# A change to a kernel

A Trainium2 kernel in raw Bass. Each change is traced through the code before it is run; then its result is given, and at the end why.

## The inputs

From the reference program:

~~~python
kernel_name = 'mk_cond_resid_d2_seqx_r4_ea204d'
_drawn_inputs = setup_inputs
def setup_inputs(seed: int=0):
    np.random.seed(seed)
    _w = jnp.asarray
    def _rec_inputs():
        import jax
        import jax.numpy as jnp
        _rk = jax.random.key(seed)
        x = -0.000125 + 0.9999 * jax.random.normal(jax.random.fold_in(_rk, 1), (16, 256, 512), jnp.float32)
        _lenS = 256 - jax.random.randint(jax.random.fold_in(_rk, 7), (16,), 0, max(1, 256 // 4) + 1, jnp.int32)
        _lenS2 = 256 - jax.random.randint(jax.random.fold_in(_rk, 8), (16,), 0, max(1, 256 // 4) + 1, jnp.int32)
        cond_2048 = 0.000782532 + 0.100527 * jax.random.normal(jax.random.fold_in(_rk, 11), (16, 512), jnp.float32)
        return (x, cond_2048)
    x, cond_2048 = _rec_inputs()
    def _L0_cond_setup():
        import jax, jax.numpy as jnp
        import numpy as np
        key = jax.random.key(seed)
        k1, k2 = jax.random.split(key)
        B, T, C, K = (4, 1024, 512, 4)
        x = jax.random.normal(k1, (B, T, C), dtype=jnp.float32)
        w = jax.random.normal(k2, (K, 1, C), dtype=jnp.float32) * 0.1
        return {'x': x, 'w': w}
    _L0_cond_all = _L0_cond_setup()
    _L0_cond_in = {k: v for k, v in _L0_cond_all.items() if k in ()}
    del _L0_cond_all
    def _L1_cond_setup():
        import jax, jax.numpy as jnp
        import numpy as np
        B, T, D = (16, 128, 512)
        key = jax.random.key(seed)
        k0, k1, k2, k3 = jax.random.split(key, 4)
        scale = 1.0 / np.sqrt(D)
        return {'initial_state': jax.random.normal(k0, (B, D), jnp.float32), 'inputs': jax.random.normal(k1, (B, T, D), jnp.float32), 'W_ih': jax.random.normal(k2, (D, 3 * D), jnp.float32) * scale, 'W_hh': jax.random.normal(k3, (D, 3 * D), jnp.float32) * scale, 'b_ih': jnp.zeros((3 * D,), jnp.float32), 'b_hh': jnp.zeros((3 * D,), jnp.float32)}
    _L1_cond_all = _L1_cond_setup()
    _L1_cond_in = {k: v for k, v in _L1_cond_all.items() if k in ('W_ih', 'W_hh', 'b_ih', 'b_hh')}
    del _L1_cond_all
    return {'x': x, 'cond_2048': cond_2048, 'L1_cond_W_ih': _L1_cond_in['W_ih'], 'L1_cond_W_hh': _L1_cond_in['W_hh'], 'L1_cond_b_ih': _L1_cond_in['b_ih'], 'L1_cond_b_hh': _L1_cond_in['b_hh']}
def setup_inputs(seed=0):
    import zlib
    import numpy as np
    out = dict(_drawn_inputs(seed))
    spreads = {'L1_cond_b_ih': (0.0, 0.1), 'L1_cond_b_hh': (0.0, 0.1)}
    factors = {}
    for name, (base, spread) in spreads.items():
        noise = np.random.default_rng([zlib.crc32(name.encode()), seed]).standard_normal(out[name].shape)
        drawn = base * np.exp(spread * noise) if base else spread * noise
        out[name] = jnp.asarray(drawn.astype(out[name].dtype))
    for name, factor in factors.items():
        out[name] = (out[name] * factor).astype(out[name].dtype)
    return out
~~~

## The kernel

This version passes the check below.

~~~python
import concourse.bass as bass
from concourse import mybir
from contextlib import ExitStack
F32 = mybir.dt.float32
BF16 = mybir.dt.bfloat16
ALU = mybir.AluOpType
ACT = mybir.ActivationFunctionType
P = 128
J, C, D = 4, 4, 32
B, T, F = 16, 256, 512
K = 16
CB = C * B
H = 2
CH = C // H
HB = CH * B
G = 2 * CH
TB = 16
NB = T // TB
BANDED = range(1, C)
NQ = P // G
W2 = 2 * TB
LONG = [(a, min(a + W2, T)) for a in range(W2 + TB, T, W2)]
KEEP = 144
LAP = K - 1 + W2
QT = 4
NT = TB // QT
TAPS = 3 * K
FEW = 4
WARM = 6
LATE = 22
IDLE = {0: 5, 1: 3}
M2 = T // 2
RZ, IN, END = CH * D, 3 * CH * D, 4 * CH * D
Q = 3
THIN = 245
STORES = [(n * TB, (n + 1) * TB) for n in range(NB - 1)] + [(T - 16, T - 8), (T - 8, T - 2), (T - 2, T - 1)]
def build(nc, x, cond, w_ih, w_hh, b_ih, b_hh, out):
    assert J * D == P
    ctx = ExitStack()
    with ctx:
        def sb(name, shape, dt=F32):
            return ctx.enter_context(nc.sbuf_tensor(name, shape, dt))
        def pb(name, n=512):
            return ctx.enter_context(nc.psum_tensor(name, [P, n], F32))
        def sem(name):
            return ctx.enter_context(nc.semaphore(name))
        def halves(name):
            return [sem(f"{name}{f}") for f in range(H)]
        x1 = sb("x1", [P, C, KEEP * B])
        xs = sb("xs", [P, C, TB * B])
        xw = {c: sb(f"xw{c}", [P, NQ, 2, B]) for c in BANDED}
        tz = {c: sb(f"tz{c}", [P, NQ, G * K]) for c in BANDED}
        xb = [sb(f"xb{k}", [P, C, LAP * B]) for k in range(2)]
        cpad = sb("cpad", [P, C, TAPS])
        eye = sb("eye", [P, P])
        wih = sb("wih", [P, C, 3 * C, P])
        whh = sb("whh", [P, C, 4 * F])
        cnd = sb("cnd", [P, C, B])
        bih = sb("bih", [P, 3 * C])
        bhh = sb("bhh", [P, 3 * C])
        bcol = sb("bcol", [P, H, 4, CH])
        bc = sb("bc", [P, H, END])
        pre = sb("pre", [P, B])
        zeros = sb("zeros", [P, 512], BF16)
        gt = sb("gt", [P, H, G, D])
        gn = sb("gn", [P, 2, 2, H, CH, B, 2])
        rz = sb("rz", [P, H, 2, HB, 2])
        an = sb("an", [P, H, HB, 2])
        zcp = sb("zcp", [P, H, 2 * CH, B, 2])
        nzh = sb("nzh", [P, H, 2 * CH, B, 2])
        hp = sb("hp", [P, 2, 2 * C + 1, B, 2])
        pg = [[pb(f"pg{q}{f}") for f in range(H)] for q in range(Q)]
        pcv = [pb(f"pcv{q}") for q in range(2)]
        scratch = nc.dram_tensor("taps", (P, C, TAPS), F32)
        s_cnd = sem("s_cnd")
        s_small = sem("s_small")
        s_xs = sem("s_xs")
        s_wih = [sem(f"s_wih{c}") for c in range(C)]
        s_whh = [sem(f"s_whh{c}") for c in range(C)]
        s_whn = sem("s_whn")
        s_xw = {c: sem(f"s_xw{c}") for c in BANDED}
        s_xe = sem("s_xe")
        s_early = sem("s_early")
        s_xb = [[sem(f"s_xb{k}{c}") for c in range(C)] for k in range(len(LONG))]
        s_scr = sem("s_scr")
        s_tz = {c: sem(f"s_tz{c}") for c in BANDED}
        s_out = [sem(f"s_out{k}") for k in range(len(STORES))]
        s_zero = sem("s_zero")
        s_clear = sem("s_clear")
        s_cp = sem("s_cp")
        s_band = sem("s_band")
        s_bits = sem("s_bits")
        s_bcol = sem("s_bcol")
        s_bc = sem("s_bc")
        s_first = sem("s_first")
        s_eye = sem("s_eye")
        s_dg = sem("s_dg")
        s_c3 = sem("s_c3")
        s_ev = sem("s_ev")
        s_long = sem("s_long")
        s_cv = sem("s_cv")
        s_x1 = sem("s_x1")
        s_seed = halves("s_seed")
        s_gi = halves("s_gi")
        s_tin = halves("s_tin")
        s_gh = halves("s_gh")
        s_trz = halves("s_trz")
        s_tn = halves("s_tn")
        s_rz = halves("s_rz")
        s_zc = halves("s_zc")
        s_zh = halves("s_zh")
        s_an = halves("s_an")
        s_n = halves("s_n")
        s_h = halves("s_h")
        s_o = sem("s_o")
        s_last = sem("s_last")
        s_fin = halves("s_fin")
        block = ctx.enter_context(nc.Block())
        def h_of(t, c):
            return hp[:, (t + 1) % 2, 1:, :, 1].rearrange("p (c u) b -> p u c b", u=2)[:, 0, c]
        def diagonal(lag):
            return xb[0][:, :, :].rearrange("p c n -> p (c n)")[:, lag * P:(lag + 1) * P]
        def chunks(a):
            return a.rearrange("p (c b) -> p c b", b=B)
        def x1_of(c, a, b):
            return x1[:, c, a % KEEP * B:(a % KEEP + b - a) * B]
        def window(k):
            return xb[k % 2]
        def products(t):
            def until(t):
                n = C * (t + 1) if t <= THIN else C * (THIN + 1) + (C - 1) * (t - THIN)
                return 2 * H * C + min(n, H * C * (M2 - 2))
            return range(until(t - 1), until(t))
        def inputs(t):
            return range(t + 2, min(t + 3, T))
        def share(total, steps, t):
            a, b = steps
            return range(total * min(max(t - a, 0), b - a) // (b - a), total * min(max(t + 1 - a, 0), b - a) // (b - a))
        ROUNDS = {1: 4, 2: 6, 3: 9}
        TURNED = {1: (5, 7), 2: (7, 9), 3: (10, 12)}
        EARLY = (1, 12)
        SPANS = [(a - W2 - 4, a - 4) for a, _ in LONG]
        BAND = {1: 0, 2: 2, 3: 4}
        WINDOWS = {1: (1, 3), 2: (3, 5), 3: (5, 7)}
        PIECES = 4
        FIRST = [(lag, c) for lag in range(FEW) for c in range(C - 1)]
        REST = [(lag, c) for lag in range(K) for c in range(C - 1)]
        TAPPED = [(pair, lag) for pair in range(C // 2) for lag in range(K)]
        LEFT, WHOLE, RIGHT = 0, 1, 2
        LONGS = 3 * len(TAPPED)
        def arriving(k, c):
            at = SPANS[k][0] + K * (c // 2) - 3 * (c % 2)
            return (at - 3, at - 1) if k == c == 0 else (at - 6, at - 2)
        @block.sync
        def _(sp):
            def band(c, g):
                if c == BANDED[0] and g == 0:
                    sp.wait_ge(s_scr, 16)
                    sp.wait_ge(s_band, len(BANDED))
                sp.dma_start(tz[c][W2 * g:W2 * (g + 1), :, g * K:(g + 1) * K],
                             bass.AP(scratch, (g * C + c) * TAPS, [[1, W2], [G * C * TAPS, NQ], [1, K]])
                             ).then_inc(s_tz[c], 16)
            def load(c, q):
                i, g = divmod(q, G)
                sp.dma_start(xw[c][W2 * g:W2 * (g + 1), :, i, :],
                             x[:, c, TB * i * B:(TB * i + W2) * B].rearrange("(p e) (w b) -> e w p b", e=G, b=B)[g]
                             ).then_inc(s_xw[c], 16)
            def load_long(k, c, i):
                a, b = LONG[k]
                if i == c == k == 0:
                    sp.wait_ge(s_c3, 1)
                if i == c == 0 and k == 1:
                    sp.wait_ge(s_early, K)
                if i == 0 and k >= 2:
                    sp.wait_ge(s_long, LONGS * (k - 2) + 3 * K * (c // 2 + 1))
                n = (K - 1 + b - a) * B
                at, to = n * i // PIECES, n * (i + 1) // PIECES
                first = (a - K + 1) * B
                sp.dma_start(window(k)[:, c, at:to], x[:, c, first + at:first + to]).then_inc(s_xb[k][c], 16)
            def store(k, c):
                a, b = STORES[k]
                sp.wait_ge(s_o, b)
                sp.dma_start(out[:, c, a * B:b * B], x1_of(c, a, b)).then_inc(s_out[k], 16)
            sp.dma_start(cnd[:, :, :], cond).then_inc(s_cnd, 16)
            sp.dma_start(xs[:, :, :], x[:, :, 0:TB * B]).then_inc(s_xs, 16)
            for c in range(C):
                sp.dma_start(wih[:, c, :, :], w_ih[:, c, :, :]).then_inc(s_wih[c], 16)
            for c in range(C):
                sp.dma_start(whh[:, c, F:], w_hh[:, c, :]).then_inc(s_whh[c], 16)
            sp.wait_ge(s_whh[C - 2], 16)
            sp.dma_start(xb[1][:, 0, :], x[:, 0, B:(W2 + TB) * B]).then_inc(s_xe, 16)
            for t in range(T):
                sp.wait_ge(s_h[0], t + 1)
                for c in BANDED:
                    if t == BAND[c]:
                        for g in range(G):
                            band(c, g)
                    for q in share(2 * G, WINDOWS[c], t):
                        load(c, q)
                for k in range(len(LONG)):
                    for c in range(C):
                        for i in share(PIECES, arriving(k, c), t):
                            load_long(k, c, i)
                for k, (a, b) in enumerate(STORES[:NB - 1]):
                    for c in share(C, (b, b + C), t):
                        store(k, c)
                for k, (a, b) in enumerate(STORES[NB - 1:-1], NB - 1):
                    if b == t:
                        sp.wait_ge(s_o, b)
                        sp.dma_start(out[:, :, a * B:b * B], x1_of(slice(None), a, b)).then_inc(s_out[k], 16)
            a, b = STORES[-1]
            sp.wait_ge(s_o, b)
            sp.dma_start(out[:, :, a * B:b * B], x1_of(slice(None), a, b)).then_inc(s_out[len(STORES) - 1], 16)
            sp.wait_ge(s_o, T)
            sp.dma_start(out[:, 0:CH, (T - 1) * B:], x1_of(slice(0, CH), T - 1, T)).then_inc(s_fin[0], 16)
            sp.wait_ge(s_last, 1)
            sp.dma_start(out[:, CH:, (T - 1) * B:], x1_of(slice(CH, C), T - 1, T)).then_inc(s_fin[1], 16)
            for k in range(len(STORES)):
                sp.wait_ge(s_out[k], 16 * (C if k < NB - 1 else 1))
            for f in range(H):
                sp.wait_ge(s_fin[f], 16)
        @block.gpsimd
        def _(pool):
            pool.memset(cpad[:, :, :], 0.0).then_inc(s_cp, 1)
            pool.memset(eye[:, :], 1.0).then_inc(s_eye, 1)
            pool.wait_ge(s_eye, 1)
            pool.affine_select(eye[:, :], eye[:, :], [[-1, P]], ALU.is_equal, 0.0, base=0,
                               channel_multiplier=1).then_inc(s_eye, 1)
            pool.wait_ge(s_cnd, 16)
            pool.wait_ge(s_cp, 1)
            pool.tensor_copy(cpad[:, :, K:2 * K], cnd[:, :, :]).then_inc(s_cp, 1)
            pool.wait_ge(s_cp, 2)
            pool.tensor_scalar(cpad[:, :, 2 * K - 1:2 * K], cpad[:, :, 2 * K - 1:2 * K], 1.0, None,
                               ALU.add).then_inc(s_cp, 1)
            pool.memset(an[:, :, :, :], 0.0).then_inc(s_zero, 1)
            pool.memset(rz[:, :, :, :, :], 0.0).then_inc(s_zero, 1)
            pool.memset(zcp[:, :, :, :, :], 0.0).then_inc(s_zero, 1)
            pool.memset(nzh[:, :, :, :, :], 0.0).then_inc(s_zero, 1)
            pool.wait_ge(s_bc, H)
            for c in BANDED:
                pool.memset(tz[c][:, :, :], 0.0).then_inc(s_band, 1)
            def add_out(t):
                for f in range(H):
                    pool.wait_ge(s_h[f], t + 2)
                o = x1_of(slice(None), t, t + 1)
                pool.tensor_tensor(o, o, h_of(t, slice(None)), ALU.add).then_inc(s_o, 1)
            for t in range(T):
                for f in range(H):
                    pool.wait_ge(s_rz[f], t + 1)
                    pool.wait_ge(s_h[f], t + 1)
                    pool.tensor_tensor(nzh[:, f, ::2, :, 1], chunks(rz[:, f, 1, :, 1]),
                                       h_of(t - 1, slice(f * CH, (f + 1) * CH)),
                                       ALU.mult).then_inc(s_zh[f], 1)
                    if f == 0 and t:
                        add_out(t - 1)
            pool.wait_ge(s_h[0], T + 1)
            o = x1_of(slice(0, CH), T - 1, T)
            pool.tensor_tensor(o, o, h_of(T - 1, slice(0, CH)), ALU.add).then_inc(s_o, 1)
        @block.tensor
        def _(pe):
            def product(q):
                m, f, c = q // (H * C), q // C % H, q % C
                if m < 2 and f == 0:
                    pe.wait_ge(s_wih[c], 16)
                if m < 2 and c < C - 1:
                    pe.wait_ge(s_first, len(FIRST))
                if c == 0:
                    pe.wait_ge(s_seed[f], m + 1)
                    if FEW <= 2 * m < TB:
                        pe.wait_ge(s_first, len(FIRST) + len(REST))
                    elif TB <= 2 * m < LONG[0][0]:
                        pe.wait_ge(s_x1, NT * len(BANDED))
                        pe.wait_ge(s_early, K)
                    elif 2 * m >= LONG[0][0]:
                        pe.wait_ge(s_long, LONGS * sum(a <= 2 * m for a, _ in LONG))
                for j in range(J):
                    i = pe.matmul(pg[m % Q][f][D * j:D * (j + 1), RZ:END], x1_of(c, 2 * m, 2 * m + 2),
                                  wih[:, c, :, :].rearrange("p (g k) (j d) -> p j g k d", g=3, j=J)
                                  [:, j, :, f * CH:(f + 1) * CH],
                                  start=False, stop=True, skip_group_check=True)
                if c == C - 1:
                    i.then_inc(s_gi[f], 1)
            def recur(t, f, c):
                for j in range(J):
                    i = pe.matmul(pg[t // 2 % Q][f][D * j:D * (j + 1), 0:IN],
                                  hp[:, t % 2, 2 * c + 1 - t % 2:2 * c + 3 - t % 2, :, 1].rearrange("p u b -> p (u b)"),
                                  whh[:, c, 0:3 * F].rearrange("p (g j f n) -> p j f g n", g=3, j=J, f=H)[:, j, f],
                                  start=False, stop=True, skip_group_check=True)
                return i
            def recur_first(f, c):
                hh = hp[:, 0, 2 * c + 1:2 * c + 3, :, 1].rearrange("p u b -> p (u b)")
                for j in range(J):
                    o = pg[0][f][D * j:D * (j + 1), :]
                    pe.matmul(o[:, RZ:IN], hh,
                              whh[:, c, F:3 * F].rearrange("p (g j f n) -> p j f g n", g=2, j=J, f=H)[:, j, f],
                              start=False, stop=True, skip_group_check=True)
                    i = pe.matmul(o[:, 0:RZ], hh,
                                  whh[:, c, 3 * F:].rearrange("p (j f n) -> p j f n", j=J, f=H)[:, j, f],
                                  start=False, stop=True, skip_group_check=True)
                return i
            def turn(c, r):
                k = c - BANDED[0]
                if r == 0:
                    pe.wait_ge(s_xw[c], 128)
                    pe.wait_ge(s_tz[c], 64)
                    if k >= 2:
                        pe.wait_ge(s_x1, NT * (k - 1))
                for j in range(J):
                    i = pe.matmul(pcv[k % 2][D * j:D * (j + 1), r * G * K:(r + 1) * G * K],
                                  xw[c][:, j * NQ // J + r, :, :].rearrange("p i b -> p (i b)"),
                                  tz[c][:, j * NQ // J + r, :], start=True, stop=True)
                if r == NQ // J - 1:
                    i.then_inc(s_cv, 1)
            def tap(lag, w, begin=False):
                return pe.matmul(pcv[0][:, lag * B:TB * B], w, xs[:, C - 1, 0:(TB - lag) * B],
                                 start=begin, stop=lag == K - 1, skip_group_check=True)
            pe.wait_ge(s_clear, 1)
            for q in range(Q):
                for f in range(H):
                    pe.matmul(pg[q][f][:, :], zeros[:, 0:P], zeros[:, :], start=True, stop=True).then_inc(s_bits, 1)
            for _ in range(WARM):
                pe.matmul(pcv[0][:, :], zeros[:, 0:P], zeros[:, :], start=True, stop=True)
            pe.wait_ge(s_xs, 16)
            pe.wait_ge(s_eye, 2)
            tap(0, eye[:, :], True)
            for lag in range(K):
                pe.wait_ge(s_dg, lag + 1)
                i = tap(lag, diagonal(lag))
            i.then_inc(s_c3, 1)
            for c in range(C):
                if c == C - 1:
                    pe.wait_ge(s_ev, 1)
                for m in range(2):
                    for f in range(H):
                        product((m * H + f) * C + c)
            pe.wait_ge(s_tin[0], 1)
            pe.wait_ge(s_tin[1], 1)
            for f in range(H):
                pe.wait_ge(s_h[f], 1)
            for c in range(C):
                pe.wait_ge(s_whh[c], 16)
                if c < C - 1:
                    pe.wait_ge(s_whn, c + 1)
                for f in range(H):
                    if c < C - 1:
                        recur(0, f, c)
                    else:
                        recur_first(f, c).then_inc(s_gh[f], 1)
                for _ in range(IDLE.get(c, 0)):
                    pe.matmul(pcv[0][:, :], zeros[:, 0:P], zeros[:, :], start=True, stop=True)
            pe.wait_ge(s_whn, C)
            for q in products(0):
                product(q)
            for t in range(1, T):
                m = t // 2
                pe.wait_ge(s_h[0], t + 1)
                recur(t, 0, 0)
                recur(t, 0, 1)
                if t % 2 == 0:
                    pe.wait_ge(s_tin[1], m + 1)
                recur(t, 1, 0)
                pe.wait_ge(s_h[1], t + 1)
                recur(t, 0, 2)
                recur(t, 0, 3).then_inc(s_gh[0], 1)
                recur(t, 1, 1)
                recur(t, 1, 2)
                recur(t, 1, 3).then_inc(s_gh[1], 1)
                if t % 2:
                    pe.wait_ge(s_tin[0], min(m + 2, M2))
                for c in range(C):
                    for q in products(t)[c:c + 1]:
                        product(q)
                    for e, at in ROUNDS.items():
                        for r in range(2 * c, 2 * c + 2):
                            if t == at:
                                turn(e, r)
        @block.scalar
        def _(act):
            def seed(m, f):
                if m < Q:
                    act.wait_ge(s_bits, 2 * Q)
                    act.wait_ge(s_bc, H)
                else:
                    act.wait_ge(s_tn[f], 2 * (m - Q) + 2)
                act.activation(pg[m % Q][f][:, 0:END], bc[:, f, :], ACT.Copy).then_inc(s_seed[f], 1)
            act.dma_start(bih[:, :], b_ih).then_inc(s_small, 16)
            act.dma_start(bhh[:, :], b_hh).then_inc(s_small, 16)
            act.wait_ge(s_cp, 3)
            act.dma_start(scratch[:, :, :], cpad[:, :, :]).then_inc(s_scr, 16)
            act.wait_ge(s_eye, 2)
            act.wait_ge(s_cnd, 16)
            for lag in range(K):
                act.activation(diagonal(lag), eye[:, :], ACT.Copy, scale=cnd[:, C - 1, K - 1 - lag:K - lag]).then_inc(s_dg, 1)
            for m in range(Q):
                for f in range(H):
                    seed(m, f)
            act.wait_ge(s_c3, 1)
            act.activation(x1[:, C - 1, 0:TB * B], pcv[0][:, 0:TB * B], ACT.Copy).then_inc(s_ev, 1)
            act.activation(pre[:, :], cnd[:, 0, :], ACT.Sigmoid)
            for c in range(C):
                act.wait_ge(s_whh[c], 16)
                act.activation(whh[:, c, 0:F], whh[:, c, 3 * F:], ACT.Copy).then_inc(s_whn, 1)
            act.wait_ge(s_zero, 4)
            for t in range(T):
                u = slice(t % 2 * B, (t % 2 + 1) * B)
                for f in range(H):
                    act.wait_ge(s_trz[f], t + 1)
                    act.activation(rz[:, f, :, :, 1].rearrange("p g (c b) -> p (g c) b", b=B), gt[:, f, :, u],
                                   ACT.Sigmoid).then_inc(s_rz[f], 1)
                    act.activation(zcp[:, f, ::2, :, 1], gt[:, f, CH:, u],
                                   ACT.Sigmoid, scale=-1.0).then_inc(s_zc[f], 1)
                    act.wait_ge(s_an[f], t + 1)
                    act.activation(nzh[:, f, ::2, :, 0], chunks(an[:, f, :, 1]), ACT.Tanh).then_inc(s_n[f], 1)
                if t % 2 and t // 2 + Q < M2:
                    for f in range(H):
                        seed(t // 2 + Q, f)
        @block.vector
        def _(dve):
            def first(q):
                lag, c = FIRST[q]
                if lag:
                    dve.wait_ge(s_first, q - (C - 1) + 1)
                a, b = lag, FEW
                o = x1[:, c, a * B:b * B]
                dve.scalar_tensor_tensor(o, xs[:, c, (a - lag) * B:(b - lag) * B], cnd[:, c, K - 1 - lag:K - lag],
                                         o if lag else xs[:, c, a * B:b * B], ALU.mult, ALU.add).then_inc(s_first, 1)
            def rest(q):
                lag, c = REST[q]
                if lag:
                    dve.wait_ge(s_first, len(FIRST) + q - (C - 1) + 1)
                a, b = max(FEW, lag), TB
                o = x1[:, c, a * B:b * B]
                dve.scalar_tensor_tensor(o, xs[:, c, (a - lag) * B:(b - lag) * B], cnd[:, c, K - 1 - lag:K - lag],
                                         o if lag else xs[:, c, a * B:b * B], ALU.mult, ALU.add).then_inc(s_first, 1)
            def long(k, i, part):
                pair, lag = TAPPED[i]
                c = 2 * pair + (part != WHOLE)
                a, b = LONG[k]
                half = (b - a) // 2 * B
                lo, hi = {LEFT: (0, half), WHOLE: (0, 2 * half), RIGHT: (half, 2 * half)}[part]
                if lag == 0:
                    dve.wait_ge(s_xb[k][c], 16 * PIECES)
                if i == 0 and part == LEFT and b > KEEP:
                    for n in range(max(a - KEEP, 0) // TB, (b - 1 - KEEP) // TB + 1):
                        dve.wait_ge(s_out[n], 16 * C)
                if lag:
                    dve.wait_ge(s_long, LONGS * k + 3 * (i - 1) + part + 1)
                o, xx = x1_of(c, a, b)[:, lo:hi], window(k)
                now = xx[:, c, (K - 1) * B + lo:(K - 1) * B + hi]
                dve.scalar_tensor_tensor(o, xx[:, c, (K - 1 - lag) * B + lo:(K - 1 - lag) * B + hi],
                                         cnd[:, c, K - 1 - lag:K - lag],
                                         o if lag else now, ALU.mult, ALU.add).then_inc(s_long, 1)
            def tapped(t):
                return [(k, t - at) for k, (at, to) in enumerate(SPANS) if at <= t < to]
            def early(lag):
                if lag:
                    dve.wait_ge(s_early, lag)
                else:
                    dve.wait_ge(s_xe, 16)
                o, xx, n = x1_of(0, TB, TB + W2), xb[1], W2 * B
                dve.scalar_tensor_tensor(o, xx[:, 0, (K - 1 - lag) * B:(K - 1 - lag) * B + n],
                                         cnd[:, 0, K - 1 - lag:K - lag],
                                         o if lag else xx[:, 0, (K - 1) * B:(K - 1) * B + n],
                                         ALU.mult, ALU.add).then_inc(s_early, 1)
            def spread(c, q):
                k = c - BANDED[0]
                if q == 0:
                    dve.wait_ge(s_cv, k + 1)
                lo, hi = K - 1 - q * QT, K - 1 - q * QT - QT
                cols = pcv[k % 2][:, :].rearrange("p (d s) -> p s d", s=K)[:, lo:(hi if hi >= 0 else None):-1, :]
                o = x1[:, c, TB * B:(TB + W2) * B].rearrange("p (i t b) -> p t i b", i=2, b=B)[:, q * QT:(q + 1) * QT]
                dve.transpose(o, cols).then_inc(s_x1, 1)
            def transpose_in(m, f):
                dve.wait_ge(s_gi[f], m + 1)
                dve.transpose(gn[:, m % 2, :, f, :, :, 1].rearrange("p u c b -> p c u b"),
                              pg[m % Q][f][:, IN:END]).then_inc(s_tin[f], 1)
            def transpose_rz(t, f):
                dve.wait_ge(s_gh[f], t + 1)
                dve.transpose(gt[:, f, :, :].rearrange("p c r -> p (c r)"),
                              pg[t // 2 % Q][f][:, RZ:IN]).then_inc(s_trz[f], 1)
            def transpose_n(t, f):
                dve.transpose(gn[:, t // 2 % 2, :, f, :, :, 0].rearrange("p u c b -> p c u b"),
                              pg[t // 2 % Q][f][:, 0:RZ]).then_inc(s_tn[f], 1)
            def scan_n(t, f):
                dve.wait_ge(s_rz[f], t + 1)
                dve.wait_ge(s_tn[f], t + 1)
                dve.wait_ge(s_tin[f], t // 2 + 1)
                dve.tensor_tensor_scan(an[:, f].rearrange("p n s -> p (n s)"),
                                       rz[:, f, 0].rearrange("p n s -> p (n s)"),
                                       gn[:, t // 2 % 2, t % 2, f].rearrange("p c b s -> p (c b s)"),
                                       0.0, ALU.mult, ALU.add).then_inc(s_an[f], 1)
            def scan_h(t, f):
                dve.wait_ge(s_n[f], t + 1)
                dve.wait_ge(s_zh[f], t + 1)
                dve.wait_ge(s_zc[f], t + 1)
                if t > 1:
                    dve.wait_ge(s_o, t - 1)
                a, n = 2 * f * CH + 1, 2 * CH - 1
                dve.tensor_tensor_scan(hp[:, (t + 1) % 2, a:a + n].rearrange("p c b s -> p (c b s)"),
                                       zcp[:, f, 0:n].rearrange("p c b s -> p (c b s)"),
                                       nzh[:, f, 0:n].rearrange("p c b s -> p (c b s)"),
                                       0.0, ALU.mult, ALU.add).then_inc(s_h[f], 1)
            dve.memset(zeros[:, :], 0.0).then_inc(s_clear, 1)
            dve.memset(hp[:, :, :, :, :], 0.0).then_inc(s_clear, 1)
            dve.wait_ge(s_cnd, 16)
            dve.wait_ge(s_clear, 2)
            for f in range(H):
                dve.tensor_copy(h_of(-1, slice(f * CH, (f + 1) * CH)),
                                cnd[:, f * CH:(f + 1) * CH, :]).then_inc(s_h[f], 1)
            dve.wait_ge(s_small, 32)
            dve.tensor_copy(bcol[:, :, 3, :], bih[:, 2 * C:].rearrange("p (f k) -> p f k", f=H)).then_inc(s_bcol, 1)
            dve.tensor_copy(bcol[:, :, 0, :], bhh[:, 2 * C:].rearrange("p (f k) -> p f k", f=H)).then_inc(s_bcol, 1)
            for g in range(2):
                dve.tensor_tensor(bcol[:, :, 1 + g, :], bih[:, g * C:(g + 1) * C].rearrange("p (f k) -> p f k", f=H),
                                  bhh[:, g * C:(g + 1) * C].rearrange("p (f k) -> p f k", f=H),
                                  ALU.add).then_inc(s_bcol, 1)
            dve.wait_ge(s_bcol, 4)
            for f in range(H):
                dve.transpose(bc[:, f, :].rearrange("p (k d) -> p k d", d=D),
                              bcol[:, f].rearrange("p s k -> p (s k)").unsqueeze(2).to_broadcast([P, 4 * CH, D])
                              ).then_inc(s_bc, 1)
            dve.wait_ge(s_xs, 16)
            for q in range(len(FIRST)):
                first(q)
            for q in range(len(REST) - LATE):
                rest(q)
            dve.wait_ge(s_zero, 4)
            transpose_in(0, 0)
            transpose_in(0, 1)
            for q in range(len(REST) - LATE, len(REST)):
                rest(q)
            for t in range(T):
                transpose_rz(t, 0)
                transpose_n(t, 0)
                for i in inputs(t):
                    transpose_in(i // H, i % H)
                scan_n(t, 0)
                transpose_rz(t, 1)
                transpose_n(t, 1)
                scan_h(t, 0)
                scan_n(t, 1)
                for k, i in tapped(t):
                    long(k, i, LEFT)
                scan_h(t, 1)
                for k, i in tapped(t):
                    long(k, i, WHOLE)
                    long(k, i, RIGHT)
                for c, steps in TURNED.items():
                    for q in share(NT, steps, t):
                        spread(c, q)
                for lag in share(K, EARLY, t):
                    early(lag)
            dve.wait_ge(s_h[1], T + 1)
            o = x1_of(slice(CH, C), T - 1, T)
            dve.tensor_tensor(o, o, h_of(T - 1, slice(CH, C)), ALU.add).then_inc(s_last, 1)
    return nc
def kernel(x, cond_2048, L1_cond_W_ih, L1_cond_W_hh, L1_cond_b_ih, L1_cond_b_hh):
    import numpy as np
    import concourse.bacc as bacc
    from concourse.bass_utils import run_bass_kernel_spmd
    def rows(a):
        return np.ascontiguousarray(np.asarray(a).reshape(J, C, D, -1).transpose(0, 2, 1, 3).reshape(P, C, -1))
    def bias(b):
        return np.ascontiguousarray(np.asarray(b).reshape(3, J, C, D).transpose(1, 3, 0, 2).reshape(P, 3 * C))
    w_ih = rows(L1_cond_W_ih).reshape(P, C, 3, J, C, D).transpose(0, 1, 2, 4, 3, 5).reshape(P, C, 3 * C, P)
    arrays = {
        "x": rows(np.asarray(x).transpose(2, 1, 0).reshape(F, T * B)),
        "cond": rows(np.asarray(cond_2048).T),
        "w_ih": np.ascontiguousarray(w_ih),
        "w_hh": rows(L1_cond_W_hh),
        "b_ih": bias(L1_cond_b_ih),
        "b_hh": bias(L1_cond_b_hh),
    }
    nc = bacc.Bacc("TRN2", target_bir_lowering=False, num_devices=1)
    args = [nc.dram_tensor(n, a.shape, F32, kind="ExternalInput").ap() for n, a in arrays.items()]
    out = nc.dram_tensor("out", (P, C, T * B), F32, kind="ExternalOutput").ap()
    build(nc, *args, out)
    r = run_bass_kernel_spmd(nc, [arrays], core_ids=[0])
    got = r.results[0]["out"].reshape(J, D, C, T, B).transpose(4, 3, 0, 2, 1)
    return np.ascontiguousarray(got.reshape(B, T, F))
~~~

## The check

Each version is built for the chip and then run in the instruction-level simulator with its race detector on. The run must end, and the outputs must be finite and agree with the reference within bounds. A version can fail by a data race, a semaphore race, a deadlock, NaN or inf, wrong values, a read of memory that it has not written, or a refusal by the build. The simulator fills memory that was never written with NaN and refuses most reads of bytes that still belong to an earlier tile. The race detector takes semaphore waits and drains, with what follows from them, as order. Queue order serves between TensorE's matmuls and transposes, except in the row-tile case below; on another engine it does not order a compute instruction's write after an earlier compute instruction's read, whatever the distance. It also counts as data races, when nothing orders them, two engines on one PSUM bank and 32-partition quadrant, reads included; two matmuls from different row tiles of one tiling mode into one bank and quadrant; and two Pool instructions in which different Q7 cores both read or both write the same 16 partitions, the cores being counted from each operand's start partition. A wait on an engine's compute instruction covers its earlier compute instructions. Most reads of SBUF or PSUM bytes last written under another tensor's name are refused, padding included.

## Change 1, to the kernel above

~~~diff
--- before.py
+++ after.py
@@ -32,7 +32,11 @@
 M2 = T // 2
 RZ, IN, END = CH * D, 3 * CH * D, 4 * CH * D
 Q = 3
-THIN = 245
+FAST = 8
+M0 = 2 * FAST
+LAST = T // 4 - 1
+FORM = (12, 24)
+PREPARE = 6
 STORES = [(n * TB, (n + 1) * TB) for n in range(NB - 1)] + [(T - 16, T - 8), (T - 8, T - 2), (T - 2, T - 1)]
 def build(nc, x, cond, w_ih, w_hh, b_ih, b_hh, out):
     assert J * D == P
@@ -62,6 +66,15 @@
         bc = sb("bc", [P, H, END])
         pre = sb("pre", [P, B])
         zeros = sb("zeros", [P, 512], BF16)
+        wt = sb("wt", [P, 4, CH, 6, P])
+        sx = sb("sx", [P, 2, 4, CH, 2 * B])
+        base = sb("base", [P, END + IN])
+        delta = sb("delta", [P, IN])
+        e27 = sb("e27", [P, 2, IN])
+        e4 = sb("e4", [P, IN])
+        q21 = sb("q21", [P, END])
+        q12 = sb("q12", [P, END])
+        q22 = sb("q22", [P, END])
         gt = sb("gt", [P, H, G, D])
         gn = sb("gn", [P, 2, 2, H, CH, B, 2])
         rz = sb("rz", [P, H, 2, HB, 2])
@@ -112,6 +125,19 @@
         s_an = halves("s_an")
         s_n = halves("s_n")
         s_h = halves("s_h")
+        s_prep = sem("s_prep")
+        s_wt = sem("s_wt")
+        s_sx = sem("s_sx")
+        s_open = sem("s_open")
+        s_base = sem("s_base")
+        s_p1 = sem("s_p1")
+        s_p67 = sem("s_p67")
+        s_p5 = sem("s_p5")
+        s_e27 = sem("s_e27")
+        s_e4 = sem("s_e4")
+        s_q21 = sem("s_q21")
+        s_q12 = sem("s_q12")
+        s_q22 = sem("s_q22")
         s_o = sem("s_o")
         s_last = sem("s_last")
         s_fin = halves("s_fin")
@@ -127,10 +153,8 @@
         def window(k):
             return xb[k % 2]
         def products(t):
-            def until(t):
-                n = C * (t + 1) if t <= THIN else C * (THIN + 1) + (C - 1) * (t - THIN)
-                return 2 * H * C + min(n, H * C * (M2 - 2))
-            return range(until(t - 1), until(t))
+            return range(min(2 * H * C + C * t, H * C * M0), min(2 * H * C + C * (t + 1), H * C * M0))
+        stage, total = pcv
         def inputs(t):
             return range(t + 2, min(t + 3, T))
         def share(total, steps, t):
@@ -139,18 +163,24 @@
         ROUNDS = {1: 4, 2: 6, 3: 9}
         TURNED = {1: (5, 7), 2: (7, 9), 3: (10, 12)}
         EARLY = (1, 12)
-        SPANS = [(a - W2 - 4, a - 4) for a, _ in LONG]
+        SPANS = [(a - W2 - 6, a - 6) for a, _ in LONG]
         BAND = {1: 0, 2: 2, 3: 4}
         WINDOWS = {1: (1, 3), 2: (3, 5), 3: (5, 7)}
         PIECES = 4
         FIRST = [(lag, c) for lag in range(FEW) for c in range(C - 1)]
         REST = [(lag, c) for lag in range(K) for c in range(C - 1)]
-        TAPPED = [(pair, lag) for pair in range(C // 2) for lag in range(K)]
-        LEFT, WHOLE, RIGHT = 0, 1, 2
-        LONGS = 3 * len(TAPPED)
+        EVERY = [(lag, c) for c in range(C) for lag in range(K)]
+        LEFT, RIGHT, WHOLE = 0, 1, 2
+        LONGS = 3 * W2
         def arriving(k, c):
-            at = SPANS[k][0] + K * (c // 2) - 3 * (c % 2)
+            at = SPANS[k][0] + W2 // C * c
             return (at - 3, at - 1) if k == c == 0 else (at - 6, at - 2)
+        def convolved(t):
+            return LONGS * sum(a <= t for a, _ in LONG)
+        def block_of(m, c):
+            return x1_of(slice(CH * c, CH * (c + 1)), 2 * m, 2 * m + 2)
+        def ready(g):
+            return FAST <= g <= LAST
         @block.sync
         def _(sp):
             def band(c, g):
@@ -172,7 +202,7 @@
                 if i == c == 0 and k == 1:
                     sp.wait_ge(s_early, K)
                 if i == 0 and k >= 2:
-                    sp.wait_ge(s_long, LONGS * (k - 2) + 3 * K * (c // 2 + 1))
+                    sp.wait_ge(s_long, LONGS * (k - 2) + W2 // C * 3 * (c + 1))
                 n = (K - 1 + b - a) * B
                 at, to = n * i // PIECES, n * (i + 1) // PIECES
                 first = (a - K + 1) * B
@@ -244,7 +274,70 @@
                     pool.wait_ge(s_h[f], t + 2)
                 o = x1_of(slice(None), t, t + 1)
                 pool.tensor_tensor(o, o, h_of(t, slice(None)), ALU.add).then_inc(s_o, 1)
+            def prepare(n):
+                if n == 0:
+                    pool.memset(base[:, END:], 0.0).then_inc(s_prep, 1)
+                    pool.tensor_copy(base[:, 0:END], bc[:, 0, :]).then_inc(s_prep, 1)
+                elif n == 1:
+                    pool.tensor_copy(q21[:, 0:RZ], bc[:, 0, 0:RZ]).then_inc(s_prep, 1)
+                    pool.tensor_copy(q12[:, 0:RZ], bc[:, 1, 0:RZ]).then_inc(s_prep, 1)
+                elif n == 2:
+                    pool.tensor_copy(q22[:, 0:RZ], bc[:, 1, 0:RZ]).then_inc(s_prep, 1)
+                elif n == 3:
+                    pool.tensor_tensor(delta[:, :], bc[:, 1, RZ:END], bc[:, 0, RZ:END], ALU.subtract).then_inc(s_prep, 1)
+            def weights(n):
+                i, g = divmod(n, 3)
+                if i >= 2:
+                    pool.wait_ge(s_wt, 3 * (i - 2) + g + 1 if i == 2 else 3 * 2 + g + 1)
+                def part(c, f):
+                    return wih[:, CH * c:CH * (c + 1), C * g + CH * f:C * g + CH * (f + 1), :]
+                def form(i):
+                    return wt[:, i, :, CH * g:CH * (g + 1), :]
+                a, b = [(part(0, 1), part(0, 0)), (part(1, 1), part(0, 1)),
+                        (part(1, 1), form(0)), (part(1, 0), form(2))][i]
+                pool.tensor_tensor(form(i), a, b, ALU.subtract).then_inc(s_wt, 1)
+            def mixed(g, i):
+                n = 4 * (g - FAST)
+                into = sx[:, g % 2]
+                if i == 0:
+                    pool.wait_ge(s_long, convolved(4 * g))
+                    pool.tensor_tensor(into[:, 2], block_of(2 * g, 0), block_of(2 * g + 1, 0),
+                                       ALU.subtract).then_inc(s_sx, 1)
+                elif i == 1:
+                    pool.tensor_tensor(into[:, 0], block_of(2 * g + 1, 0), block_of(2 * g + 1, 1),
+                                       ALU.add).then_inc(s_sx, 1)
+                elif i == 2:
+                    pool.wait_ge(s_sx, n + 2)
+                    pool.tensor_tensor(into[:, 1], into[:, 0], block_of(2 * g, 0), ALU.subtract).then_inc(s_sx, 1)
+                elif i == 3:
+                    pool.wait_ge(s_sx, n + 3)
+                    pool.tensor_tensor(into[:, 3], block_of(2 * g, 1), into[:, 1], ALU.subtract).then_inc(s_sx, 1)
+            def between(t):
+                pool.wait_ge(s_h[1], t + 1)
+                r, g = t % 4, t // 4 + 1
+                prepare(t - PREPARE)
+                if FORM[0] <= t < FORM[1]:
+                    weights(t - FORM[0])
+                if r == 3 and ready(g + 1):
+                    mixed(g + 1, 0)
+                if not ready(g):
+                    return
+                n = g - FAST + 1
+                if r == 0:
+                    mixed(g, 1)
+                    mixed(g, 2)
+                elif r == 1:
+                    mixed(g, 3)
+                    pool.wait_ge(s_e27, n)
+                    pool.tensor_tensor(q21[:, RZ:END], e27[:, 0, :], e27[:, 1, :], ALU.add).then_inc(s_q21, 1)
+                elif r == 2:
+                    pool.wait_ge(s_e4, n)
+                    pool.tensor_tensor(q12[:, RZ:END], e4[:, :], delta[:, :], ALU.add).then_inc(s_q12, 1)
+                    pool.wait_ge(s_q12, n)
+                    pool.tensor_tensor(q22[:, RZ:END], q12[:, RZ:END], e27[:, 1, :], ALU.add).then_inc(s_q22, 1)
             for t in range(T):
+                if t:
+                    between(t)
                 for f in range(H):
                     pool.wait_ge(s_rz[f], t + 1)
                     pool.wait_ge(s_h[f], t + 1)
@@ -271,8 +364,6 @@
                     elif TB <= 2 * m < LONG[0][0]:
                         pe.wait_ge(s_x1, NT * len(BANDED))
                         pe.wait_ge(s_early, K)
-                    elif 2 * m >= LONG[0][0]:
-                        pe.wait_ge(s_long, LONGS * sum(a <= 2 * m for a, _ in LONG))
                 for j in range(J):
                     i = pe.matmul(pg[m % Q][f][D * j:D * (j + 1), RZ:END], x1_of(c, 2 * m, 2 * m + 2),
                                   wih[:, c, :, :].rearrange("p (g k) (j d) -> p j g k d", g=3, j=J)
@@ -280,6 +371,77 @@
                                   start=False, stop=True, skip_group_check=True)
                 if c == C - 1:
                     i.then_inc(s_gi[f], 1)
+            def p1(g):
+                pe.wait_ge(s_base, g - FAST + 1)
+                if 4 * g >= LONG[0][0]:
+                    pe.wait_ge(s_long, convolved(4 * g))
+                else:
+                    pe.wait_ge(s_x1, NT * len(BANDED))
+                    pe.wait_ge(s_early, K)
+                for c in range(CH):
+                    i = times(stage, RZ, x1_of(c, 4 * g, 4 * g + 2), c, 0)
+                i.then_inc(s_p1, 1)
+            def times(out, at, left, c, f, part=slice(0, CH)):
+                for j in range(J):
+                    i = pe.matmul(out[D * j:D * (j + 1), at:at + IN].rearrange("p (g k d) -> p g k d", g=3, d=D)[:, :, part, :],
+                                  left,
+                                  wih[:, c, :, :].rearrange("p (g f k) (j d) -> p j f g k d", g=3, f=H, j=J)
+                                  [:, j, f, :, part, :],
+                                  start=False, stop=True, skip_group_check=True)
+                return i
+            def times_formed(out, at, left, n, c, part=slice(0, CH)):
+                for j in range(J):
+                    i = pe.matmul(out[D * j:D * (j + 1), at:at + IN].rearrange("p (g k d) -> p g k d", g=3, d=D)[:, :, part, :],
+                                  left,
+                                  wt[:, n, c, :, :].rearrange("p (g k) (j d) -> p j g k d", g=3, j=J)
+                                  [:, j, :, part, :],
+                                  start=False, stop=True, skip_group_check=True)
+                return i
+            def p2(g, c, part):
+                pe.wait_ge(s_seed[0], 2 * g + 1)
+                return times(pg[2 * g % Q][0], RZ, x1_of(CH + c, 4 * g, 4 * g + 2), CH + c, 0, part)
+            def p3(g):
+                pe.wait_ge(s_seed[1], 2 * g + 1)
+                pe.wait_ge(s_sx, 4 * (g - FAST) + 4)
+                for c in range(CH):
+                    i = times(pg[2 * g % Q][1], RZ, sx[:, g % 2, 3, c, :], CH + c, 1)
+                i.then_inc(s_gi[1], 1)
+            def p4(g, c, part):
+                pe.wait_ge(s_seed[0], 2 * g + 2)
+                return times_formed(pg[(2 * g + 1) % Q][0], RZ, x1_of(CH + c, 4 * g + 2, 4 * g + 4), 3, c, part)
+            def p5(g):
+                pe.wait_ge(s_e27, g - FAST + 1)
+                for c in range(CH):
+                    i = times_formed(stage, RZ, sx[:, g % 2, 0, c, :], 0, c)
+                i.then_inc(s_p5, 1)
+            def p6(g):
+                pe.wait_ge(s_seed[0], 2 * g + 1)
+                pe.wait_ge(s_sx, 4 * (g - FAST) + 3)
+                for c in range(CH):
+                    times_formed(stage, RZ, sx[:, g % 2, 1, c, :], 2, c)
+            def p7(g, c):
+                pe.wait_ge(s_sx, 4 * (g - FAST) + 1)
+                return times_formed(stage, END, sx[:, g % 2, 2, c, :], 1, c)
+            ALL, FRONT, BACK = slice(0, CH), slice(0, 1), slice(1, CH)
+            def group(t):
+                r, g = t % 4, t // 4 + 1
+                if r == 0 and ready(g):
+                    p6(g)
+                    p7(g, 1).then_inc(s_p67, 1)
+                    p2(g, 0, FRONT)
+                if r == 1 and ready(g):
+                    p5(g)
+                    p2(g, 0, BACK)
+                    p2(g, 1, ALL).then_inc(s_gi[0], 1)
+                if r == 2 and ready(g):
+                    p4(g, 0, ALL)
+                    p4(g, 1, FRONT)
+                    p3(g)
+                if r == 3 and ready(g):
+                    p4(g, 1, BACK).then_inc(s_gi[0], 1)
+                if r == 3 and ready(g + 1):
+                    p1(g + 1)
+                    p7(g + 1, 0)
             def recur(t, f, c):
                 for j in range(J):
                     i = pe.matmul(pg[t // 2 % Q][f][D * j:D * (j + 1), 0:IN],
@@ -374,6 +536,12 @@
                         for r in range(2 * c, 2 * c + 2):
                             if t == at:
                                 turn(e, r)
+                if t == FORM[0]:
+                    pe.wait_ge(s_x1, NT * len(BANDED))
+                    pe.matmul(stage[:, :], zeros[:, 0:P], zeros[:, :], start=True, stop=True).then_inc(s_open, 1)
+                if t == 4 * FAST - 5:
+                    pe.wait_ge(s_wt, 12)
+                group(t)
         @block.scalar
         def _(act):
             def seed(m, f):
@@ -383,6 +551,34 @@
                 else:
                     act.wait_ge(s_tn[f], 2 * (m - Q) + 2)
                 act.activation(pg[m % Q][f][:, 0:END], bc[:, f, :], ACT.Copy).then_inc(s_seed[f], 1)
+            def fill(m, f, source):
+                act.wait_ge(s_tn[f], 2 * (m - Q) + 2)
+                act.activation(pg[m % Q][f][:, 0:END], source, ACT.Copy).then_inc(s_seed[f], 1)
+            def staged(t):
+                r, g = t % 4, t // 4 + 1
+                n = g - FAST + 1
+                if r == 0 and ready(g):
+                    act.wait_ge(s_p1, n)
+                    fill(2 * g, 0, stage[:, 0:END])
+                if r == 0 and ready(g - 1):
+                    act.wait_ge(s_q22, n - 1)
+                    fill(2 * g - 1, 1, q22[:, :])
+                if r == 1 and ready(g):
+                    act.wait_ge(s_p67, n)
+                    act.activation(e27[:, :, :].rearrange("p s n -> p (s n)"), stage[:, RZ:END + IN],
+                                   ACT.Copy).then_inc(s_e27, 1)
+                if r == 2 and ready(g):
+                    act.wait_ge(s_p5, n)
+                    act.activation(e4[:, :], stage[:, RZ:END], ACT.Copy).then_inc(s_e4, 1)
+                    act.wait_ge(s_q21, n)
+                    fill(2 * g + 1, 0, q21[:, :])
+                    act.wait_ge(s_q12, n)
+                    fill(2 * g, 1, q12[:, :])
+                if r == 3 and ready(g + 1):
+                    if g + 1 == FAST:
+                        act.wait_ge(s_open, 1)
+                        act.wait_ge(s_prep, 6)
+                    act.activation(stage[:, 0:END + IN], base[:, :], ACT.Copy).then_inc(s_base, 1)
             act.dma_start(bih[:, :], b_ih).then_inc(s_small, 16)
             act.dma_start(bhh[:, :], b_hh).then_inc(s_small, 16)
             act.wait_ge(s_cp, 3)
@@ -411,9 +607,10 @@
                                    ACT.Sigmoid, scale=-1.0).then_inc(s_zc[f], 1)
                     act.wait_ge(s_an[f], t + 1)
                     act.activation(nzh[:, f, ::2, :, 0], chunks(an[:, f, :, 1]), ACT.Tanh).then_inc(s_n[f], 1)
-                if t % 2 and t // 2 + Q < M2:
+                if t % 2 and t // 2 + Q < M0:
                     for f in range(H):
                         seed(t // 2 + Q, f)
+                staged(t + 1)
         @block.vector
         def _(dve):
             def first(q):
@@ -433,23 +630,23 @@
                 dve.scalar_tensor_tensor(o, xs[:, c, (a - lag) * B:(b - lag) * B], cnd[:, c, K - 1 - lag:K - lag],
                                          o if lag else xs[:, c, a * B:b * B], ALU.mult, ALU.add).then_inc(s_first, 1)
             def long(k, i, part):
-                pair, lag = TAPPED[i]
-                c = 2 * pair + (part != WHOLE)
+                lag, c = EVERY[2 * i + (part == WHOLE)]
                 a, b = LONG[k]
-                half = (b - a) // 2 * B
-                lo, hi = {LEFT: (0, half), WHOLE: (0, 2 * half), RIGHT: (half, 2 * half)}[part]
-                if lag == 0:
+                n = (b - a) * B
+                lo, hi = {LEFT: (0, n // 2), RIGHT: (n // 2, n), WHOLE: (0, n)}[part]
+                if lag == 0 and part == LEFT:
                     dve.wait_ge(s_xb[k][c], 16 * PIECES)
                 if i == 0 and part == LEFT and b > KEEP:
                     for n in range(max(a - KEEP, 0) // TB, (b - 1 - KEEP) // TB + 1):
                         dve.wait_ge(s_out[n], 16 * C)
                 if lag:
-                    dve.wait_ge(s_long, LONGS * k + 3 * (i - 1) + part + 1)
-                o, xx = x1_of(c, a, b)[:, lo:hi], window(k)
+                    dve.wait_ge(s_long, LONGS * k + 3 * i + (2 if part == WHOLE else 0))
+                xx, sums = window(k), total[:, lo:hi]
                 now = xx[:, c, (K - 1) * B + lo:(K - 1) * B + hi]
-                dve.scalar_tensor_tensor(o, xx[:, c, (K - 1 - lag) * B + lo:(K - 1 - lag) * B + hi],
+                dve.scalar_tensor_tensor(x1_of(c, a, b)[:, lo:hi] if lag == K - 1 else sums,
+                                         xx[:, c, (K - 1 - lag) * B + lo:(K - 1 - lag) * B + hi],
                                          cnd[:, c, K - 1 - lag:K - lag],
-                                         o if lag else now, ALU.mult, ALU.add).then_inc(s_long, 1)
+                                         sums if lag else now, ALU.mult, ALU.add).then_inc(s_long, 1)
             def tapped(t):
                 return [(k, t - at) for k, (at, to) in enumerate(SPANS) if at <= t < to]
             def early(lag):
@@ -471,7 +668,12 @@
                 o = x1[:, c, TB * B:(TB + W2) * B].rearrange("p (i t b) -> p t i b", i=2, b=B)[:, q * QT:(q + 1) * QT]
                 dve.transpose(o, cols).then_inc(s_x1, 1)
             def transpose_in(m, f):
-                dve.wait_ge(s_gi[f], m + 1)
+                if f == 0 or m < M0:
+                    dve.wait_ge(s_gi[f], m + 1)
+                elif m % 2 == 0:
+                    dve.wait_ge(s_gi[f], M0 + (m - M0) // 2 + 1)
+                else:
+                    dve.wait_ge(s_seed[f], m + 1)
                 dve.transpose(gn[:, m % 2, :, f, :, :, 1].rearrange("p u c b -> p c u b"),
                               pg[m % Q][f][:, IN:END]).then_inc(s_tin[f], 1)
             def transpose_rz(t, f):
@@ -543,8 +745,8 @@
                     long(k, i, LEFT)
                 scan_h(t, 1)
                 for k, i in tapped(t):
+                    long(k, i, RIGHT)
                     long(k, i, WHOLE)
-                    long(k, i, RIGHT)
                 for c, steps in TURNED.items():
                     for q in share(NT, steps, t):
                         spread(c, q)
~~~

### Trace

1. Hunks in order.
 - Constants: `THIN` goes; `FAST`=8, `M0`=16, `LAST`=63, `FORM`, `PREPARE` arrive.
 - SBUF: `wt`, `sx`, `base`, `delta`, `e27`, `e4`, `q21`, `q12`, `q22`. Thirteen semaphores.
 - `products` stops at m=16. `stage, total = pcv` renames two PSUM banks. `SPANS` moves two steps earlier, and `EVERY` replaces `TAPPED`.
 - SP: the `s_long` wait in `load_long`.
 - Pool: `prepare`, `weights`, `mixed`, `between`.
 - PE: `product` loses its `s_long` wait; `p1`..`p7`, `group` and an opening matmul on `stage` are added.
 - ACT: `fill`, `staged`; `seed` stops at `M0`.
 - DVE: `long` sums in `total`, RIGHT now precedes WHOLE, and `transpose_in` has new waits.

2. Space. The old tensors: x1 36864, xs 4096, xw 12288, tz 24576, xb 24064, cpad 768, eye 512, wih 24576, whh 32768, cnd to zeros 3552, gt to hp 8960. That makes 173024 bytes. New: wt 24576, sx 2048, base 1792, delta 768, e27 1536, e4 768, q's 3072, or 34560. The total of 207584 is below the about 208 KiB which the Trainium skill's SBUF page gives as usable. It fits.

3. Arithmetic. Let A11 = times 4g,4g+1 with channel blocks 0,1. `sx` holds S1=A21+A22, S2=S1-A11, S3=A11-A21, S4=A12-S2. `wt` holds T1=B12-B11, T3=B22-B12, T2=B22-T1 and B21-T2.
 - `stage` starts as bias0, takes P1, and is copied as the seed of C11, to which `p2` adds P2.
 - Then P6 goes in, so `e27[0]`=bias0+P1+P6 and `e27[1]`=P7. `q21` is their sum, and `p4` adds A22(B21-T2), giving C21.
 - `p5` makes `e4`=bias0+P1+P6+P5. `q12` adds bias1-bias0 and `p3` adds P3: C12. `q22`=`q12`+P7: C22.
 The values are right.

4. `long`. For i=0: LEFT and RIGHT at lag 0 and WHOLE at lag 1, which waits for 3i+2=2. For i=1, LEFT and RIGHT at lag 2 wait for 3; i=7 ends channel 0 with lag 15 into x1. At i=8, lag 0 writes `total` again with no `s_long` wait. Is the read by the previous WHOLE unordered? That WHOLE is in step t-1. In step t `transpose_rz` follows it, ACT waits `s_trz`, and `scan_n` waits `s_rz` before LEFT, so the chain orders it. The last trip, a=240, uses 256 columns of `total`.

5. `total` against `spread(2)`. `turn(2)` fills pcv[1] at t=6, `spread` reads it at t=7,8, and `long` starts at t=10. The same `s_trz`/`s_rz` chain closes this. `stage` as pcv[0]: `turn(3)` at t=9, spread at t=10,11, and PE waits `s_x1`≥12 before its opening matmul, which sets the written bits of all 512 columns. The first base fill waits `s_open`.

6. Readiness of x1. For a=48 the span is 10..41; `mixed(12,0)` and `p1(12)` run at t=43 and wait `s_long`. For g=8 the `s_long` wait is 0, but Pool has waited `s_h[1]`≥28, which covers the DVE's spreads and early taps.

7. Seeds. For f=0: m=16 at `staged(28)`, m=17 at `staged(30)`. For f=1: m=16 at `staged(30)`, m=17 at `staged(32)`, m=127 at `staged(252)`. Counts rise in m, as `s_seed[f]` ≥ m+1 requires. `s_gi[1]` gains one per g, matching M0+(m-M0)//2+1. Does a cycle appear? `p1(8)` at PE t=27 needs `s_base` from ACT after t=26; `staged(28)` needs `p1`; `q12` at Pool t=30 needs `s_h[1]`≥31, reached at the end of t=29. No cycle.

8. `stage` between PE and ACT, g=8. PE at t=27 runs `p1(g + 1)` then `p7(g + 1, 0)`. The increment is in `p1`: `i.then_inc(s_p1, 1)`, on its last matmul. `p7(8,0)` then issues four matmuls into `stage` at columns `END` to 448, one per 32-partition quadrant. Its only wait is `pe.wait_ge(s_sx, 4 * (g - FAST) + 1)`, on Pool's `mixed(8,0)`.
 ACT runs `act.wait_ge(s_p1, n)` with n=1, then `fill(2 * g, 0, stage[:, 0:END])`, which waits `s_tn[0]`≥28 and reads columns 0 to 255 of `stage`, all partitions.
 Both use pcv[0], one 2 KiB bank, on all four quadrants. Disjoint columns do not help: the Trainium skill's PSUM page says that two engines in one bank and quadrant collide whatever the address, reads included.

9. Does another wait order them? `s_tn[0]`≥28 is the n transpose of t=27, which rests on `s_gh[0]` of t=27; that increment precedes `p1` on PE. ACT's waits in iteration 27 (`s_trz`, `s_an`) also reach no further than `s_gh` of t=27. A wait on `s_p1` covers PE's earlier instructions, not the later `p7(8,0)`. In the other direction, `p7(8,0)` waits on nothing that follows the fill; `pe.wait_ge(s_seed[0], 2 * g + 1)` stands in `p6`, at t=28. Nothing orders the pair, and the pattern returns for every g from 8 to 63.

10. Remaining `stage` uses. ACT's `e27` read waits `s_p67`, and `p5` waits `s_e27`. The `e4` read waits `s_p5`, and the next `p1` waits `s_base`, issued after it on ACT. These are closed, so `p7(g, 0)` stands alone.

11. Operands are legal: Pool touches only SBUF, matmuls write at most 192 fp32 columns, and `stage` needs 448 of 512. No build refusal, deadlock or NaN follows. The forecast is a data race: ACT's copy of `stage` against `p7(8, 0)` in the same bank, around t=27.

Verdict before the run: it fails with a data race (chance of passing: 6 in 100).

### Result

The version failed with a data race.

~~~text
PsumBankConflict: PSUM bank conflict (core 0): Activation READ(pcv0) and the earlier PE WRITE(pcv0) both use PSUM bank 6, partitions 0-31, and nothing orders them: the earlier instruction is PE instruction #1559 and engine Activation is only synchronized with PE instructions through #1558.
Prior Instruction I-5753 :  PE Matmult wait:S[s_sx]>=1 out=[dt.float32@pcv0_set+256:[[512, 32], [1, 192]]] in=[dt.float32@wt_set+1536:[[6144, 128], [128, 6], [1, 32]], dt.float32@sx_set+128:[[512, 128], [1, 32]]] start_tensor_calc=False stop_tensor_calc=True tile_size=(128, 32) tile_position=(0, 0) 
Current Instruction I-18540 : ACT Activation wait:S[s_tn0]>=28 out=[dt.float32@pg10_set:[[512, 128], [1, 256]]] in=[dt.float32@pcv0_set:[[512, 128], [1, 256]], 0, 1, 0] func=ActivationFunctionType.Copy  update:S[s_seed0]++1
~~~

## Trying a fix

Trace step 8 found it: PE #1559, the matmul on columns 256 to 447 of `pcv0`, is the first of `p7(8, 0)`; I-18540 is ACT's fill, synchronized through #1558, the end of `p1(8)`. The `s_p1` increment belongs on the last `p7` matmul.

~~~diff
--- before.py
+++ after.py
@@ -380,6 +380,5 @@
                     pe.wait_ge(s_early, K)
                 for c in range(CH):
-                    i = times(stage, RZ, x1_of(c, 4 * g, 4 * g + 2), c, 0)
-                i.then_inc(s_p1, 1)
+                    times(stage, RZ, x1_of(c, 4 * g, 4 * g + 2), c, 0)
             def times(out, at, left, c, f, part=slice(0, CH)):
                 for j in range(J):
@@ -442,5 +441,5 @@
                 if r == 3 and ready(g + 1):
                     p1(g + 1)
-                    p7(g + 1, 0)
+                    p7(g + 1, 0).then_inc(s_p1, 1)
             def recur(t, f, c):
                 for j in range(J):
~~~

The fill's `s_p1` wait now covers `p1` and all four `p7(g, 0)` matmuls, so ACT reads `stage` only afterwards. The count stays one per g. The new risk is a cycle through `s_sx`, but `mixed(g, 0)` rests on `s_h[1]` and `s_long`, neither of which needs that fill. The other `stage`, seed and `total` handovers recount as ordered, and space is unchanged. A second, hidden fault remains the main doubt. Chance of passing: 88 in 100.

The patched version passed the check.

The pass confirms that `s_p1` on the last `p7(g + 1, 0)` matmul orders ACT's copy after both writers; the patched version was not run on a chip. It cures the fault: no wait is added, but the later increment gives ACT's existing wait the order that the shared bank needs. It gives up the early release of the copy before `p7`. Issuing `p7(g, 0)` beside `p7(g, 1)`, behind the `s_seed` wait in `p6`, would order it after the copy instead; that was not run.

## Why change 1 failed

The deciding rule comes from the check and the Trainium skill's PSUM page: two engines may not access one bank and quadrant at the same time, reads included. A semaphore on a matmul covers it and earlier ones, not later ones. Before the change `s_c3`, on the last tap, guarded ACT's copy out of `pcv[0]`, and `s_ev` held PE's later writes there.

A run on a chip could go wrong: by that page a TensorE write overlapping a ScalarE read there raises `PSUM_COLLISION` and mostly gives the reader wrong data. Whether the two overlap in time on a chip was not run.

The trace in hindsight. The forecast before the run was right; steps 8 and 9 decided it.

One statement is false. Step 11: "matmuls write at most 192 fp32 columns". The added `pe.matmul(stage[:, :], zeros[:, 0:P], zeros[:, :], ...)` writes 512, a whole bank, which is still legal; `p1` to `p7` write 192 or fewer.

The space sum of 207584 bytes recounts. The pass of the patched version bears out, in the simulator, the doubts closed on space, deadlock, values and the other uses of `stage`.

To carry over. When a change lets two engines use one PSUM bank and quadrant, reads included, check that semaphore waits order every access of the one either before or after each access of the other, whatever columns they touch.
